# A change to a kernel

A Trainium2 kernel in Tile for eight cores. Each change is traced through the code before it is run; then its result is given, and at the end why.

## The inputs

From the reference program:

~~~python
kernel_name = 'mk_vit_tower_cls_d1_tok_img1024_r4_56a1a1'
~~~

The reference program's inputs, by name, type and shape, before any split over the cores:

~~~text
x: bfloat16 [8, 256, 64, 2]
cls_tok: bfloat16 [1, 1, 256]
L0_tok_log_dt: bfloat16 [256]
L0_tok_inv_A_real: bfloat16 [256, 64]
L0_tok_A_imag: bfloat16 [256, 64]
L0_tok_B_ri: bfloat16 [256, 64, 2]
L0_attn_in_proj_w: bfloat16 [1024, 256]
L0_attn_conv_w: bfloat16 [512, 1, 4]
L0_attn_conv_b: bfloat16 [512]
L0_attn_x_proj_w: bfloat16 [33, 512]
L0_attn_dt_proj_w: bfloat16 [512, 1]
L0_attn_dt_proj_b: bfloat16 [512]
L0_attn_A_log: bfloat16 [512, 16]
L0_attn_D: bfloat16 [512]
L0_attn_out_proj_w: bfloat16 [256, 512]
L0_attn_ln_gamma: bfloat16 [256]
L0_attn_ln_beta: bfloat16 [256]
L0_ffn_w_g: bfloat16 [256, 8]
L0_ffn_c_fc: bfloat16 [8, 256, 1024]
L0_ffn_c_proj: bfloat16 [8, 1024, 256]
~~~

## The kernel

This version passes the check below. Parts that the changes do not touch are left out, as marked.

~~~python
from contextlib import ExitStack
import numpy as np
import ml_dtypes
import concourse.bass as bass
import concourse.tile as tile
from concourse import mybir
F32 = mybir.dt.float32
BF = mybir.dt.bfloat16
ALU = mybir.AluOpType
ACT = mybir.ActivationFunctionType
ALL = ("core_a", "core_b", "hbm")
GROUPS = [list(range(8))]
L = 257
CH = [(0, 65), (65, 129), (129, 193), (193, 257)]
# ... lines 15 to 25 left out
def _tables(nc):
# ... lines 27 to 37 left out
    return dict(
# ... lines 39 to 41 left out
        iota8=nc.inline_tensor(np.broadcast_to(np.arange(8, dtype=np.float32), (128, 8)).copy(), name="c_iota8"),
# ... lines 43 to 47 left out
def _body(tc, ins, outs):
    nc = tc.nc
    out = outs[0]
    V, S, G, T, D = nc.vector, nc.scalar, nc.gpsimd, nc.tensor, nc.sync
    tb = _tables(nc)
    with ExitStack() as es:
        cst = es.enter_context(tc.sbuf_pool(name="cst", bufs=1))
        wrk = es.enter_context(tc.sbuf_pool(name="wrk", bufs=2))
        wp = es.enter_context(tc.sbuf_pool(name="wp", bufs=1, side="right"))
        ps2 = es.enter_context(tc.psum_pool(name="ps2", bufs=2))
        ps1 = es.enter_context(tc.psum_pool(name="ps1", bufs=1))
        fp_ = tc.sbuf_pool(name="fp", bufs=1, side="right")
        fpool = fp_.__enter__()
        kp = tc.sbuf_pool(name="kp", bufs=1)
        kpool = kp.__enter__()
        def bank(tag):
            pool = ps1 if tag in ("py", "pz") else ps2
# ... lines 65 to 70 stand in the diff
        S.dma_start(out=xk[:], in_=ins["x"].rearrange("(j c) h n r -> (c h) j (n r)", j=2))
        D.dma_start(out=prm[:, 128:256], in_=ins["L0_tok_B_ri"][:, :, :].rearrange("h n r -> h (n r)"))
        def cw_(shape, dt, name):
# ... lines 74 to 80 stand in the diff
        D.dma_start(out=alog[:], in_=ins["L0_attn_A_log"][:, :].rearrange("(t p) n -> p t n", p=128))
        xpw = cw_([33, 512], BF, "xpw")
        D.dma_start(out=xpw[:], in_=ins["L0_attn_x_proj_w"][:, :])
        rows = cw_([1, 3, 512], BF, "rows")
        D.dma_start(out=rows[:, 0, :], in_=ins["L0_attn_conv_b"][:].rearrange("(o d) -> o d", o=1))
        D.dma_start(out=rows[:, 1, :], in_=ins["L0_attn_dt_proj_w"][:, :].rearrange("d o -> o d"))
        D.dma_start(out=rows[:, 2, :], in_=ins["L0_attn_dt_proj_b"][:].rearrange("(o d) -> o d", o=1))
        clsr = cw_([1, 256], BF, "clsr")
        D.dma_start(out=clsr[:], in_=ins["cls_tok"][0])
        wo = cw_([128, 2, 512], BF, "wo")
        D.dma_start(out=wo[:], in_=ins["L0_attn_out_proj_w"][:, :].rearrange("(t p) d -> p t d", p=128))
        dsk = cw_([128, 4], BF, "dsk")
        D.dma_start(out=dsk[:], in_=ins["L0_attn_D"][:].rearrange("(t p) -> p t", p=128))
        gbb = cst.tile([128, 2, 256], BF, name="gbb")
        D.dma_start(out=gbb[:, 0, :], in_=ins["L0_attn_ln_gamma"][:].rearrange("(o d) -> o d", o=1).to_broadcast([128, 256]))
        D.dma_start(out=gbb[:, 1, :], in_=ins["L0_attn_ln_beta"][:].rearrange("(o d) -> o d", o=1).to_broadcast([128, 256]))
        wgb = cw_([128, 2, 8], BF, "wgb")
        D.dma_start(out=wgb[:], in_=ins["L0_ffn_w_g"][:, :].rearrange("(t p) e -> p t e", p=128))
        sele = cst.tile([16, 8], BF, name="sele")
        D.dma_start(out=sele[:], in_=tb["sele"][:])
        s2 = cst.tile([16, 16], F32, name="s2")
        D.dma_start(out=s2[:], in_=tb["s2"][:])
        iota8 = cst.tile([128, 8], F32, name="iota8")
        D.dma_start(out=iota8[:], in_=tb["iota8"][:])
        pid = nc.sync.partition_id()
        rkm = cst.tile([16, 8], F32, name="rkm")
# ... lines 107 to 114 left out
        ones_f = kpool.tile([128, 128], F32, name="ones_f")
        G.memset(ones_f[:], 1.0)
        ident = cst.tile([128, 128], F32, name="ident")
        identb = cst.tile([128, 128], BF, name="identb")
        def diag(dst, src, n):
            G.affine_select(out=dst, in_=src.unsqueeze(2).to_broadcast([128, n, 128]),
                            pattern=[[0, n], [-1, 128]], compare_op=ALU.is_equal, fill=0.0,
                            base=0, channel_multiplier=1)
        diag(identb[:].unsqueeze(1), ones_f[:, 0:1], 1)
        diag(ident[:].unsqueeze(1), ones_f[:, 0:1], 1)
        eps = cst.tile([128, 1], F32, name="eps")
        G.memset(eps[:], 1e-5)
        onesr = cst.tile([1, L], BF, name="onesr")
        G.memset(onesr[:], 1.0)
# ... lines 129 to 143 stand in the diff
        cwh = kt([128, 16], "cwh")
        G.tensor_scalar_mul(cwh[:], cw[:].rearrange("p t k -> p (t k)"), 0.5)
        dconv = kt([128, 16, 128], "dconv", BF)
        for i in range(4):
            diag(dconv[:, 4 * i:4 * i + 4], cwh[:, 4 * i:4 * i + 4], 4)
        pq = bank("mm")
# ... lines 150 to 159 stand in the diff
        for hh in range(2):
            o = slice(64 * hh, 64 * hh + 64)
            for j in range(2):
# ... lines 163 to 170 stand in the diff
        zz = kt([128, 2, 16], "zz")
        V.tensor_mul(zz[:], z[:], z[:])
        sm = kt([128, 16], "sm")
        V.tensor_add(sm[:], zz[:, 0], zz[:, 1])
        den = kt([128, 16], "den")
        V.scalar_tensor_tensor(den[:], z[:, 0], -2.0, sm[:], ALU.mult, ALU.add)
        V.tensor_scalar_add(den[:], den[:], 1.0)
        rden = kt([128, 16], "rden")
        V.reciprocal(rden[:], den[:])
        V.tensor_scalar(sm[:], sm[:], -1.0, 1.0, ALU.mult, ALU.add)
        da = kt([128, 2, 16], "da")
# ... lines 182 to 188 stand in the diff
        S.mul(halfI[:], ident[:], 0.5)
        An = cst.tile([128, 4, NS], F32, name="An")
        S.activation(An[:], alog[:], ACT.Exp)
        dA_w = cst.tile([128, 4 * NS, 128], BF, name="dA_w")
        dD = cst.tile([128, 4, 128], BF, name="dD")
        def dA_diag(ts_):
            for t in ts_:
                diag(dA_w[:, t * NS:(t + 1) * NS], An[:, t], NS)
        hb = fpool.tile([1, 512], BF, name="hb")
        S.mul(hb[:], rows[:, 0, :], 0.5)
        dtb = fpool.tile([1, 512], BF, name="dtb")
# ... lines 200 to 239 stand in the diff
            def __init__(self, E, h0, nh, w):
                self.E, self.h0, self.nh = E, h0, nh
                self.Pl = kt([128, 2, nh, 33], "Pl" + w)
                self.Pr = kt([128, 2, nh, 64], "Pr" + w, F32R)
                self.t = kt([128, 2, 2, nh, 32], "t" + w)
                self.G01 = kt([128, 2, nh, 2, 8], "G01" + w)
                self.Gr = kt([128, 2, nh, 4, 8], "Gr" + w, F32R)
                self.t2 = kt([128, 2, 2, nh, 16], "t2" + w)
                self.hi = kt([128, 4, 2, nh], "hi" + w)
            def cmul(self, dst, src, m, n, conj=False, t=None):
                E, nh = self.E, self.nh
                t = self.t if t is None else t
                ta = t[:, 0, :, :, 0:n]
                tb_ = t[:, 1, :, :, 0:n]
                bc = lambda r: m[:, r].unsqueeze(2).unsqueeze(1).to_broadcast([128, 2, nh, n])
                E.tensor_tensor(ta, src, bc(0), ALU.mult)
                E.tensor_tensor(tb_, src, bc(1), ALU.mult)
                s0, s1 = (ALU.add, ALU.subtract) if conj else (ALU.subtract, ALU.add)
                E.tensor_tensor(dst(0), ta[:, 0], tb_[:, 1], s0)
                E.tensor_tensor(dst(1), ta[:, 1], tb_[:, 0], s1)
            def square(self, dst, src):
                E, nh = self.E, self.nh
                a, b = self.hi[:, 2], self.hi[:, 3]
                E.tensor_tensor(a, src, src[:, 0:1].to_broadcast([128, 2, nh]), ALU.mult)
                E.tensor_tensor(b[:, 0], src[:, 1], src[:, 1], ALU.mult)
                E.tensor_tensor(dst[:, 0], a[:, 0], b[:, 0], ALU.subtract)
                E.tensor_scalar_mul(dst[:, 1], a[:, 1], 2.0)
            def g0(self):
                hs_ = slice(self.h0, self.h0 + self.nh)
                self.cmul(lambda r: self.G01[:, r, :, 0, :], xs[:, :, hs_], B2[:, :, hs_], 8)
            def powers(self):
                E, P = self.E, self.Pl
                hs_ = slice(self.h0, self.h0 + self.nh)
# ... lines 273 to 280 left out
            def last(self):
                E, nh, P = self.E, self.nh, self.Pl
                t2 = self.t[:, :, :, :, 0:31]
                bc = lambda m, r, n: m[:, r].unsqueeze(2).unsqueeze(1).to_broadcast([128, 2, nh, n])
                E.tensor_tensor(t2[:, 0], P[:, :, :, 1:32], bc(P[:, :, :, 32], 0, 31), ALU.mult)
                self.square(self.hi[:, 0], P[:, :, :, 32])
                E.tensor_tensor(t2[:, 1], P[:, :, :, 1:32], bc(P[:, :, :, 32], 1, 31), ALU.mult)
                self.cmul(lambda r: self.G01[:, r, :, 1, :], self.G01[:, :, :, 0, :], self.hi[:, 0], 8, conj=True, t=self.t2)
                self.square(self.hi[:, 1], self.hi[:, 0])
                E.tensor_tensor(self.Pr[:, 0, :, 33:64], t2[:, 0, 0], t2[:, 1, 1], ALU.subtract)
# ... lines 291 to 298 stand in the diff
                    hp = self.h0 // 2 + j
                    if True:
                        o = slice(64 * hh, 64 * hh + 64)
                        for r in range(2):
                            T.matmul(pk[hh][:, 64 * hp:64 * hp + 64],
                                     lhsT=self.Pr[o, r, 2 * j:2 * j + 2, :].rearrange("p h b -> p (h b)"),
                                     rhs=self.Gr[o, r, 2 * j:2 * j + 2].rearrange("p h a c -> p (h a c)"),
                                     start=(r == 0), stop=(r == 1))
        cg = Chain(G, 12, 4, "g")
# ... lines 308 to 315 stand in the diff
            cv.mms(hh)
            cg.mms(hh)
        ks = kt([128, 32, 16], "ks")
        for hh in range(2):
            for q in range(2):
                o = slice(64 * q, 64 * q + 64)
                (V.tensor_copy if hh == 0 else S.copy)(
                    ks[o, :, 8 * hh:8 * hh + 8].rearrange("p ac h -> p h ac"),
                    pk[hh][o].rearrange("p (h q ac) -> p h q ac", h=8, q=2)[:, :, q])
        ptr = bank("mm")
        for a in range(4):
            T.transpose(ptr[:, 128 * a:128 * a + 128], ks[:, 8 * a:8 * a + 8].rearrange("p c h -> p (c h)"), ident[:])
        kts = kt([128, 2, 4, 64], "kts")
# ... lines 329 to 334 stand in the diff
            (recv,) = cc.sems
            inc = cc.remote_dma_broadcast_einops(
                kall[:].rearrange("p q d -> p (q d)"), kts[:].rearrange("p q a b -> p (q a b)"),
                remote_sem=recv, rearrange="R (S h) f -> S (R h) f", sizes={"S": 8})
# ... lines 339 to 360 stand in the diff
        for q in range(2):
            V.bn_stats(st6[:, q], kall[:, q])
            V.bn_aggr(mv[:, q], st6[:, q])
        rs = fpool.tile([128, 2], F32, name="rs")
        S.activation(rs[:], mv[:, :, 1], ACT.Ln, bias=eps[:])
        S.activation(rs[:], rs[:], ACT.Exp, scale=-0.5)
        S.preload_act_table_set("exp_and_others")
        for q in range(2):
            V.tensor_scalar(tok[:, q, 0], kall[:, q], mv[:, q, 0:1], rs[:, q:q + 1], ALU.subtract, ALU.mult)
        pxn = bank("mm")
        for q in range(2):
            for t in range(2):
                T.transpose(pxn[:, 256 * q + 128 * t:256 * q + 128 * t + 128],
                            tok[:, q, 0, 128 * t:128 * t + 128], ident[:])
        pxv_ = pxn[:].rearrange("p (q t k) -> p t k q", q=2, t=2)
        S.copy(xnb[:, :, 4:68].rearrange("p t (k q) -> p t k q", q=2), pxv_[:, :, 0:32])
        V.tensor_copy(xnb[:, :, 68:260].rearrange("p t (k q) -> p t k q", q=2), pxv_[:, :, 32:128])
        G.tensor_tensor(tok[:, :, 1], kall[:], gbb[:, 1:2, :].to_broadcast([128, 2, 256]), ALU.add)
        for c in range(4):
            for q in range(2):
                r0 = 1 if c == 0 else 0
                D.dma_start(out=tokq[r0 + q:r0 + q + 63:2, c], in_=tok[32 * c:32 * c + 32, q])
        kp.__exit__(None, None, None)
        sp_ = tc.sbuf_pool(name="sp", bufs=1, reuse_waits="tile")
        spool = sp_.__enter__()
        xc = cst.tile([128, 4, L], BF, name="xc")
        gz = cst.tile([128, 4, L], BF, name="gz")
        dt = cst.tile([128, 4, L], BF, name="dt")
        u = cst.tile([128, 4, L], BF, name="u")
        xd = cst.tile([32, L], BF, name="xd")
        def group_banks(n):
            k = 512 // n
            if k >= 4:
                b = bank("h1")
                return [(b[:, n * i:n * i + n]) for i in range(4)], [(0, 4, b[:, 0:4 * n].rearrange("p (t l) -> p t l", t=4))]
# ... lines 396 to 402 stand in the diff
                es_ = slice(128 * i, 128 * i + 128)
                T.matmul(blk[i], lhsT=hb[:, es_], rhs=onesr[:, 0:n], start=True, stop=False)
                for k in range(4):
                    for kk in range(2):
                        T.matmul(blk[i], lhsT=wc[:, kk, k, es_], rhs=xnb[:, kk, k + l0:k + l1],
                                 start=False, stop=(k == 3 and kk == 1))
# ... lines 409 to 431 stand in the diff
                S.activation(ab[:], g, ACT.Abs)
# ... lines 433 to 439 stand in the diff
                for (a, b, g, ab) in fin:
                    V.tensor_tensor(u[:, a:b, l0:l1], dt[:, a:b, l0:l1], xc[:, a:b, l0:l1], ALU.mult)
            return done
        def front_z(l0, l1):
            n = l1 - l0
            blk, grp = group_banks(n)
            for i in range(4):
                for kk in range(2):
                    T.matmul(blk[i], lhsT=wz[:, kk, 128 * i:128 * i + 128], rhs=xnb[:, kk, 3 + l0:3 + l1],
                             start=(kk == 0), stop=(kk == 1))
            fin = []
            for (a, b, g) in grp:
                th = fpool.tile([128, b - a, n], F32, name="thz", tag="thz", bufs=2)
                S.activation(th[:], g, ACT.Tanh)
                fin.append((gz[:, a:b, l0:l1], th[:], g))
            def done():
                for (o_, th, g) in fin:
                    V.scalar_tensor_tensor(o_, th, 1.0, g, ALU.add, ALU.mult)
            return done
# ... lines 459 to 465 left out
        def bc_store():
            D.dma_start(out=scr.rearrange("c r l -> r c l"), in_=xd[:, 65:257].rearrange("r (c l) -> r c l", c=3))
        def bc_load(c):
            for g in range(2):
                D.dma_start(out=bcs[c % 2][:, g, :, 2:66],
                            in_=scr[c - 1:c, 16 * g:16 * g + 16].to_broadcast([128, NS, 64]))
        def prep_bc0(g, ev):
            l0, l1 = CH[0]
            bc = bcs[0]
            for a in range(2):
                p_ = bank("sc")
                for k in range(8):
                    r_ = 16 * g + 8 * a + k
                    T.matmul(p_[:, 64 * k:64 * k + 64], lhsT=identb[0:32, r_:r_ + 1].to_broadcast([32, 128]),
                             rhs=xd[:, 1:65], start=True, stop=True)
                ev(bc[:, g, 8 * a:8 * a + 8, 2:66], p_[:].rearrange("p (n l) -> p n l", l=64))
            if g == 0:
                p_ = bank("mm")
                T.matmul(p_[:, 0:32], lhsT=xd[:, 0:1].to_broadcast([32, 128]), rhs=identb[0:32, 0:32],
                         start=True, stop=True)
                V.tensor_copy(bc[:, :, :, 1], p_[:, 0:32].rearrange("p (g n) -> p g n", g=2))
        def prep_dA(c, t):
            l0, l1 = CH[c]
            dA = dAs[(4 * c + t) % NB]
            for a in range(2):
                p_ = bank("sc")
                for k in range(8):
                    T.matmul(p_[:, 64 * k:64 * k + 64], lhsT=dA_w[:, t * NS + 8 * a + k, :],
                             rhs=dt[:, t, l1 - 64:l1], start=True, stop=True)
                S.activation(dA[:, 8 * a:8 * a + 8, 2:66], p_[:].rearrange("p (n l) -> p n l", l=64), ACT.Exp)
        def prep_dB(c, t, E=G):
            l0, l1 = CH[c]
            q0 = l1 - 64
            dB, bc = dBs[(4 * c + t) % NDB], bcs[c % 2]
            E.tensor_tensor(dB[:, :, 2:66], u[:, t, q0:l1].unsqueeze(1).to_broadcast([128, NS, 64]),
                            bc[:, 0, :, 2:66], ALU.mult)
            if c == 0:
                E.tensor_tensor(dB[:, :, 1:2], u[:, t, 0:1].unsqueeze(1).to_broadcast([128, NS, 1]),
                                bc[:, 0, :, 1:2], ALU.mult)
        def carry(c, t):
            if c:
                s_ = 4 * c + t
                G.tensor_copy(dBs[s_ % NDB][:, :, 1:2], hs[(s_ - 4) % 5][:, :, 65:66])
        chs = {}
        def scan(c, t):
            s_ = 4 * c + t
            flat = lambda x: x[:].rearrange("p a b -> p (a b)")
            h, bc = hs[s_ % 5], bcs[c % 2]
            V.tensor_tensor_scan(flat(h), flat(dAs[s_ % NB]), flat(dBs[s_ % NDB]), 0.0, ALU.mult, ALU.add)
        def cmulh(c, t):
            s_ = 4 * c + t
            h, bc = hs[s_ % 5], bcs[c % 2]
            chh = wrk.tile([128, NS, 66], BF, name="chh")
            V.tensor_tensor(chh[:, :, 2:66], h[:, :, 2:66], bc[:, 1, :, 2:66], ALU.mult)
            if c == 0:
                V.tensor_tensor(chh[:, :, 1:2], h[:, :, 1:2], bc[:, 1, :, 1:2], ALU.mult)
            chs[s_] = chh
        def reduce_n(c, t):
            l0, l1 = CH[c]
            n = l1 - l0
            if t == 0:
                pys[c] = bank("py")
            o_ = pys[c][:, n * t:n * t + n]
            chh = chs.pop(4 * c + t)
            T.matmul(o_, lhsT=dD[:, t, :], rhs=xc[:, t, l0:l1], start=True, stop=False)
            for k in range(NS):
                T.matmul(o_, lhsT=identb[:], rhs=chh[:, k, (1 if c == 0 else 2):66], start=False, stop=(k == NS - 1))
# ... lines 533 to 564 left out
        def tail2c(c):
# ... lines 566 to 570 left out
            p_ = bank("mm")
# ... lines 572 to 574 left out
        def tail3(c, ev):
# ... lines 576 to 582 left out
            for t in range(2):
                T.matmul(pl[0:n, 0:8], lhsT=x3T[:, t], rhs=wg[:, t], start=(t == 0), stop=(t == 1))
            st[c] = pl
        def tail3b(c, E):
            l0, l1 = CH[c]
# ... lines 588 to 593 left out
            E.tensor_tensor(dl[0:n], m8[0:n, 1:2], m8[0:n, 0:1], ALU.subtract)
# ... lines 595 to 597 left out
        def tail4(c, E):
            l0, l1 = CH[c]
            n = l1 - l0
            dl, i8f = st.pop(c)
            thr_ = wrk.tile([65, 1], F32, name="thr_")
            S.activation(thr_[0:n], dl[0:n], ACT.Tanh, scale=0.5)
            pp = wrk.tile([65, 2], F32, name="pp")
            E.tensor_scalar(pp[0:n, 0:1], thr_[0:n], -0.5, 0.5, ALU.mult, ALU.add)
            E.tensor_scalar(pp[0:n, 1:2], thr_[0:n], 0.5, 0.5, ALU.mult, ALU.add)
            mwt = wrk.tile([65, 2, 16], F32, name="mwt")
            for k in range(2):
                E.tensor_scalar(mwt[0:n, 0, 8 * k:8 * k + 8], iota8[0:n], i8f[0:n, k:k + 1], None, ALU.is_equal)
                E.tensor_scalar(mwt[0:n, 1, 8 * k:8 * k + 8], iota8[0:n], i8f[0:n, k:k + 1], pp[0:n, k:k + 1],
                                ALU.is_equal, ALU.mult)
            st[c] = mwt
        def tail5(c, ev):
            l0, l1 = CH[c]
            n = l1 - l0
            mwt = st.pop(c)
            pm = bank("mm")
            for k in range(2):
                T.transpose(pm[0:16, 66 * k:66 * k + n], mwt[0:n, k, :], ident[0:n, 0:n])
            ev(mw[:, :, l0:l1], pm[0:16, 0:132].rearrange("p (k l) -> p k l", k=2)[:, :, 0:n])
        def expert(c, e):
            l0, l1 = CH[c]
            n = l1 - l0
            g_ = wrk.tile([128, 8, n], BF, name="g_", tag="g_")
            fs = 8 if n * 8 <= 512 else 4
            for f0 in range(0, 8, fs):
                p_ = bank("h1")
                for f in range(fs):
                    for t in range(2):
                        T.matmul(p_[:, n * f:n * f + n], lhsT=fcw[e][:, t, 128 * (f0 + f):128 * (f0 + f) + 128],
                                 rhs=xt[:, t, l0:l1], start=(t == 0), stop=(t == 1))
# ... lines 632 to 638 stand in the diff
            if e % 2 == 0:
                pzs[c] = bank("pz")
            pz = pzs[c]
            for m in range(2):
                w = 2 * (e % 2) + m
# ... lines 644 to 649 stand in the diff
        def moe(c, es_):
            for e in es_:
                expert(c, e)
                if e > 0:
                    proj(c, e - 1)
# ... lines 655 to 660 stand in the diff
            G.memset(t_[:, :, 0:2], 0.0)
# ... lines 662 to 730 stand in the diff
            if c < 3:
# ... lines 732 to 770 stand in the diff
        zer = ep.tile([16, L], F32, name="zer")
        G.memset(zer[:], 0.0)
        cum = ep.tile([16, L], F32, name="cum")
        V.tensor_tensor_scan(cum[:], mw[:, 0, :], zer[:], 0.0, ALU.add, ALU.add)
        cnt = cst.tile([16, 1], F32, name="cnt")
        V.tensor_copy(cnt[:], cum[:, L - 1:L])
        call = cst.tile([16, 8, 1], F32, name="call")
        with tc.collective(replica_groups=GROUPS, shared_outs=[call[:]], sems=1) as cc:
# ... lines 779 to 785 stand in the diff
        T.matmul(po[0:16, 0:8], lhsT=ident[0:16, 0:16], rhs=cm[:], start=True, stop=False)
        T.matmul(po[0:16, 0:8], lhsT=s2[:], rhs=call[:].rearrange("p r o -> p (r o)"), start=False, stop=True)
        off = cst.tile([16, 1], F32, name="off")
        V.tensor_reduce(off[:], po[0:16, 0:8], mybir.AxisListType.X, ALU.add)
        thr = cst.tile([16, 1], F32, name="thr")
        V.tensor_scalar(thr[:], off[:], -1.0, CAP, ALU.mult, ALU.add)
        wk = cst.tile([16, L], BF, name="wk")
        V.scalar_tensor_tensor(wk[:], cum[:], thr[:], mw[:, 1, :], ALU.is_le, ALU.mult)
        def weights(c):
            l0, l1 = CH[c]
            n = l1 - l0
            wbc = ep.tile([128, 8, 66], BF, name="wbc", tag="wbc", bufs=2)
            for a in range(2):
                pw = bank("sc")
                for e in range(4):
                    T.matmul(pw[:, n * e:n * e + n], lhsT=sele[:, 4 * a + e:4 * a + e + 1].to_broadcast([16, 128]),
# ... lines 802 to 820 stand in the diff
                inc = cc.remote_dma_broadcast_einops(fa[:], fo[:], remote_sem=recv, repeat="R p f -> S p R f")
# ... lines 822 to 828 stand in the diff
~~~

## The check

Each version is built for the chip and then run in the instruction-level simulator with its race detector on. The run must end, and the outputs must be finite and agree with the reference within bounds. A version can fail by a data race, a semaphore race, a deadlock, NaN or inf, wrong values, a read of memory that it has not written, or a refusal by the build. The simulator fills memory that was never written with NaN and refuses most reads of bytes that still belong to an earlier tile. Tile gives a tile its slot at its first write; tiles of one tag take their slots in the order in which the code first writes them, while other ready work may be reordered; a deadlock over slots is found when the kernel is built.

## Change 1, to the kernel above

~~~diff
--- before.py
+++ after.py
@@ -65,6 +65,7 @@
             return pool.tile([128, 512], F32, name=tag, tag=tag)
         prm = kpool.tile([32, 257], BF, name="prm")
         xk = kpool.tile([128, 2, 128], BF, name="xk")
+        S.preload_act_table_set("exp_and_others")
         D.dma_start(out=prm[:, 256:257], in_=ins["L0_tok_log_dt"][:].rearrange("(h o) -> h o", o=1))
         D.dma_start(out=prm[:, 0:64], in_=ins["L0_tok_inv_A_real"][:, :])
         S.dma_start(out=prm[:, 64:128], in_=ins["L0_tok_A_imag"][:, :])
@@ -74,7 +75,6 @@
             return kpool.tile(shape, dt, name=name)
         cw = cw_([128, 4, 4], BF, "cw")
         S.dma_start(out=cw[:], in_=ins["L0_attn_conv_w"][:, :, :].rearrange("(t p) o k -> p t (o k)", p=128))
-        S.preload_act_table_set("exp_and_others")
         wi = cw_([128, 8, 256], BF, "wi")
         D.dma_start(out=wi[:], in_=ins["L0_attn_in_proj_w"][:, :].rearrange("(t p) d -> p t d", p=128))
         alog = cw_([128, 4, NS], BF, "alog")
@@ -129,15 +129,15 @@
         def newton(var, p, k, pool, tag, E=None):
             E = E or V
             t_ = pool.tile([128, 4], F32, name="nw" + tag, tag="nw" + tag)
-            ve, y, a = t_[0:p, 0:1], t_[0:p, 1:2], t_[0:p, 2:3]
+            ve, y, a, hv = (t_[0:p, i:i + 1] for i in range(4))
             I32 = mybir.dt.int32
             V.tensor_scalar_add(ve, var, 1e-5)
             V.tensor_scalar(y.bitcast(I32), ve.bitcast(I32), 1, None, ALU.logical_shift_right)
+            E.tensor_scalar(hv, ve, -0.5, None, ALU.mult)
             E.tensor_scalar(y.bitcast(I32), y.bitcast(I32), -1.0, float(0x5F3759DF), ALU.mult, ALU.add)
             for _ in range(2):
-                E.tensor_scalar(a, ve, y, y, ALU.mult, ALU.mult)
-                E.tensor_scalar(a, a, -0.5, 1.5, ALU.mult, ALU.add)
-                E.tensor_tensor(y, y, a, ALU.mult)
+                E.tensor_scalar(a, hv, y, y, ALU.mult, ALU.mult)
+                E.tensor_scalar(y, a, 1.5, y, ALU.add, ALU.mult)
             return y
         def kt(shape, name, dt=F32):
             return kpool.tile(shape, dt, name=name)
@@ -150,10 +150,17 @@
         pqv = pq[:, 0:80].rearrange("p (q h) -> p q h", q=5)
         srcs = [prm[:, 256:257].to_broadcast([32, 64]), prm[:, 0:64], prm[:, 64:128], prm[:, 128:256:2],
                 prm[:, 129:256:2]]
-        for q, s_ in enumerate(srcs):
-            for hh in range(2):
-                o = slice(64 * hh, 64 * hh + 64)
-                T.matmul(pqv[o, q, :], lhsT=s_, rhs=identb[0:32, 16 * hh:16 * hh + 16], start=True, stop=True)
+        pq2 = bank("sc")
+        pqw = pq2[:, 0:32].rearrange("p (q h) -> p q h", q=2)
+        def params(qs, dst):
+            for i, q in enumerate(qs):
+                for hh in range(2):
+                    o = slice(64 * hh, 64 * hh + 64)
+                    T.matmul(dst[o, i, :], lhsT=srcs[q], rhs=identb[0:32, 16 * hh:16 * hh + 16], start=True, stop=True)
+        params(range(3), pqv)
+        et = kt([128, 2, 16], "et")
+        S.activation(et[:], pqv[:, 0:2], ACT.Exp)
+        params(range(3, 5), pqw)
         px = bank("mm")
         pxv = px[:, 0:256].rearrange("p (r h c) -> p r h c", r=2, h=16)
         idv = identb[:].rearrange("p (c q h) -> p q h c", c=4, q=2)
@@ -163,8 +170,6 @@
                 for r in range(2):
                     T.matmul(pxv[o, r, :, 4 * j:4 * j + 4], lhsT=xk[:, j, r::2], rhs=idv[:, hh],
                              start=True, stop=True)
-        et = kt([128, 2, 16], "et")
-        S.activation(et[:], pqv[:, 0:2], ACT.Exp)
         z = kt([128, 2, 16], "z")
         V.scalar_tensor_tensor(z[:, 0], et[:, 1], -0.5, et[:, 0], ALU.mult, ALU.mult)
         V.scalar_tensor_tensor(z[:, 1], pqv[:, 2], 0.5, et[:, 0], ALU.mult, ALU.mult)
@@ -182,7 +187,7 @@
         V.tensor_mul(da[:, 0], sm[:], rden[:])
         V.scalar_tensor_tensor(da[:, 1], z[:, 1], -2.0, rden[:], ALU.mult, ALU.mult)
         B2 = kt([128, 2, 16], "B2")
-        S.mul(B2[:], pqv[:, 3:5], 2.0)
+        S.mul(B2[:], pqw, 2.0)
         xs = kt([128, 2, 16, 8], "xs")
         S.copy(xs[:], pxv[:])
         halfI = kt([128, 128], "halfI", BF)
@@ -200,40 +205,6 @@
         S.copy(dtb[:], rows[:, 2, :])
         wg = cst.tile([128, 2, 8], F32, name="wg")
         S.copy(wg[:], wgb[:])
-        wc = fpool.tile([128, 2, 4, 512], BF, name="wc")
-        wz = fpool.tile([128, 2, 512], BF, name="wz")
-        for et_ in range(4):
-            for kk in range(2):
-                p_ = bank("h1")
-                T.matmul(p_[:], lhsT=wi[:, et_, 128 * kk:128 * kk + 128],
-                         rhs=dconv[:, 4 * et_:4 * et_ + 4, :], start=True, stop=True)
-                S.copy(wc[:, kk, :, 128 * et_:128 * et_ + 128], p_[:].rearrange("p (k e) -> p k e", k=4))
-        xpT = cst.tile([128, 4, 32], BF, name="xpT")
-        p_ = bank("h1")
-        for t in range(4):
-            T.matmul(p_[:, 32 * t:32 * t + 32], lhsT=xpw[:, 128 * t:128 * t + 128],
-                     rhs=identb[0:33, 1:33], start=True, stop=True)
-        S.copy(xpT[:], p_[:, 0:128].rearrange("p (t m) -> p t m", t=4))
-        cmp_ = fpool.tile([128, 4, 512], BF, name="cmp_")
-        for t in range(4):
-            p_ = bank("h1")
-            T.matmul(p_[:], lhsT=xpw[0:1, 128 * t:128 * t + 128], rhs=rows[:, 1, :], start=True, stop=True)
-            S.copy(cmp_[:, t, :], p_[:])
-        for kk in range(2):
-            p_ = bank("h1")
-            for et_ in range(4):
-                T.matmul(p_[:, 128 * et_:128 * et_ + 128], lhsT=wi[:, 4 + et_, 128 * kk:128 * kk + 128],
-                         rhs=halfI[:], start=True, stop=True)
-            S.copy(wz[:, kk, :], p_[:])
-        woT = cst.tile([128, 4, 256], BF, name="woT")
-        for j in range(2):
-            p_ = bank("h1")
-            for t in range(2):
-                for m in range(2):
-                    T.matmul(p_[:, 256 * t + 128 * m:256 * t + 128 * m + 128],
-                             lhsT=wo[:, m, 128 * (2 * j + t):128 * (2 * j + t) + 128], rhs=identb[:],
-                             start=True, stop=True)
-            S.copy(woT[:, 2 * j:2 * j + 2, :], p_[:].rearrange("p (t m) -> p t m", t=2))
         pk = [bank("sc"), bank("sc")]
         F32R = mybir.dt.float32r
         class Chain:
@@ -291,8 +262,9 @@
                 E.tensor_tensor(self.Pr[:, 1, :, 33:64], t2[:, 0, 1], t2[:, 1, 0], ALU.add)
                 self.cmul(lambda r: self.Gr[:, r, :, 2:4, :].rearrange("p h a c -> p h (a c)"),
                           self.G01[:].rearrange("p r h a c -> p r h (a c)"), self.hi[:, 1], 16, conj=True, t=self.t2)
-            def round(self):
+            def round_p(self):
                 S.copy(self.Pr[:, :, :, 0:33], self.Pl[:])
+            def round_g(self):
                 S.copy(self.Gr[:, :, :, 0:2, :], self.G01[:])
             def mms(self, hh):
                 for j in range(self.nh // 2):
@@ -308,8 +280,52 @@
         cv = Chain(V, 0, 12, "v")
         for ch in (cg, cv):
             ch.powers()
+        wc = fpool.tile([128, 2, 4, 512], BF, name="wc")
+        wz = fpool.tile([128, 2, 512], BF, name="wz")
+        for et_ in range(4):
+            for kk in range(2):
+                p_ = bank("h1")
+                T.matmul(p_[:], lhsT=wi[:, et_, 128 * kk:128 * kk + 128],
+                         rhs=dconv[:, 4 * et_:4 * et_ + 4, :], start=True, stop=True)
+                S.copy(wc[:, kk, :, 128 * et_:128 * et_ + 128], p_[:].rearrange("p (k e) -> p k e", k=4))
+        for ch in (cg, cv):
+            ch.round_p()
+        xpT = cst.tile([128, 4, 32], BF, name="xpT")
+        p_ = bank("h1")
+        for t in range(4):
+            T.matmul(p_[:, 32 * t:32 * t + 32], lhsT=xpw[:, 128 * t:128 * t + 128],
+                     rhs=identb[0:33, 1:33], start=True, stop=True)
+        S.copy(xpT[:], p_[:, 0:128].rearrange("p (t m) -> p t m", t=4))
+        cmp_ = fpool.tile([128, 4, 512], BF, name="cmp_")
+        for t in range(4):
+            p_ = bank("h1")
+            T.matmul(p_[:], lhsT=xpw[0:1, 128 * t:128 * t + 128], rhs=rows[:, 1, :], start=True, stop=True)
+            S.copy(cmp_[:, t, :], p_[:])
+        for ch in (cg, cv):
             ch.last()
-            ch.round()
+        for ch in (cg, cv):
+            ch.round_g()
+        warm = ps1.tile([128, 512], F32, name="warm", tag="pz")
+        def keep_warm(k, rhs=None):
+            for _ in range(k):
+                T.matmul(warm[:], lhsT=identb[:], rhs=dconv[:, 0:4, :] if rhs is None else rhs, start=True, stop=True)
+        keep_warm(5)
+        tokq = cst.tile([65, 4, 2, 256], F32, name="tokq")
+        xnb = fpool.tile([128, 2, L + 3], BF, name="xnb")
+        G.memset(xnb[:, :, 0:3], 0.0)
+        cst6 = kt([1, 6], "cst6")
+        cmv = kt([1, 2], "cmv")
+        V.bn_stats(cst6[:], clsr[:])
+        V.bn_aggr(cmv[:], cst6[:])
+        crs = newton(cmv[:, 1:2], 1, 1, kpool, "c")
+        V.tensor_scalar(tokq[0:1, 0, 0], clsr[:], cmv[:, 0:1], crs, ALU.subtract, ALU.mult)
+        G.tensor_tensor(tokq[0:1, 0, 1], clsr[:], gbb[0:1, 1, :], ALU.add)
+        xclsb = kt([1, 256], "xclsb", BF)
+        V.tensor_copy(xclsb[:], tokq[0:1, 0, 0])
+        p_ = bank("h1")
+        for t in range(2):
+            T.matmul(p_[:, t:t + 1], lhsT=xclsb[:, 128 * t:128 * t + 128], rhs=onesr[:, 0:1], start=True, stop=True)
+        S.copy(xnb[:, :, 3], p_[:, 0:2])
         G.tensor_scalar_mul(An[:], An[:], -1.0)
         dA_diag(range(2))
         for hh in range(2):
@@ -329,6 +345,21 @@
         for q in range(2):
             (V.tensor_copy if q == 0 else S.copy)(
                 kts[:, q], ptr[:].rearrange("p (a q b) -> p q a b", a=4, q=2)[:, q])
+        for kk in range(2):
+            p_ = bank("h1")
+            for et_ in range(4):
+                T.matmul(p_[:, 128 * et_:128 * et_ + 128], lhsT=wi[:, 4 + et_, 128 * kk:128 * kk + 128],
+                         rhs=halfI[:], start=True, stop=True)
+            S.copy(wz[:, kk, :], p_[:])
+        woT = cst.tile([128, 4, 256], BF, name="woT")
+        for j in range(2):
+            p_ = bank("h1")
+            for t in range(2):
+                for m in range(2):
+                    T.matmul(p_[:, 256 * t + 128 * m:256 * t + 128 * m + 128],
+                             lhsT=wo[:, m, 128 * (2 * j + t):128 * (2 * j + t) + 128], rhs=identb[:],
+                             start=True, stop=True)
+            S.copy(woT[:, 2 * j:2 * j + 2, :], p_[:].rearrange("p (t m) -> p t m", t=2))
         S.preload_act_table_set("natural_log_exp_and_others")
         kall = fpool.tile([128, 2, 256], F32, name="kall")
         with tc.collective(replica_groups=GROUPS, shared_outs=[kall[:]], sems=1) as cc:
@@ -339,22 +370,7 @@
             cc.wait_inc(recv, inc, acquire=[kall[:]])
         dA_diag(range(2, 4))
         diag(dD[:], dsk[:], 4)
-        tokq = cst.tile([65, 4, 2, 256], F32, name="tokq")
-        xnb = fpool.tile([128, 2, L + 3], BF, name="xnb")
-        G.memset(xnb[:, :, 0:3], 0.0)
-        cst6 = kt([1, 6], "cst6")
-        cmv = kt([1, 2], "cmv")
-        V.bn_stats(cst6[:], clsr[:])
-        V.bn_aggr(cmv[:], cst6[:])
-        crs = newton(cmv[:, 1:2], 1, 1, kpool, "c")
-        V.tensor_scalar(tokq[0:1, 0, 0], clsr[:], cmv[:, 0:1], crs, ALU.subtract, ALU.mult)
-        G.tensor_tensor(tokq[0:1, 0, 1], clsr[:], gbb[0:1, 1, :], ALU.add)
-        xclsb = kt([1, 256], "xclsb", BF)
-        V.tensor_copy(xclsb[:], tokq[0:1, 0, 0])
-        p_ = bank("h1")
-        for t in range(2):
-            T.matmul(p_[:, t:t + 1], lhsT=xclsb[:, 128 * t:128 * t + 128], rhs=onesr[:, 0:1], start=True, stop=True)
-        S.copy(xnb[:, :, 3], p_[:, 0:2])
+        keep_warm(6, kall[:, 0].bitcast(BF))
         tok = fpool.tile([128, 2, 2, 256], F32, name="tok")
         st6 = fpool.tile([128, 2, 6], F32, name="st6")
         mv = fpool.tile([128, 2, 2], F32, name="mv")
@@ -396,7 +412,7 @@
             b = [bank("h1"), bank("h1")]
             return ([b[i // 2][:, n * (i % 2):n * (i % 2) + n] for i in range(4)],
                     [(2 * j, 2 * j + 2, b[j][:, 0:2 * n].rearrange("p (t l) -> p t l", t=2)) for j in range(2)])
-        def front_xc(l0, l1):
+        def front_xc(l0, l1, tanh=True):
             n = l1 - l0
             blk, grp = group_banks(n)
             for i in range(4):
@@ -409,23 +425,35 @@
             fin = []
             for (a, b, g) in grp:
                 th = fpool.tile([128, b - a, n], F32, name="th", tag="th", bufs=2)
-                S.activation(th[:], g, ACT.Tanh)
+                if tanh:
+                    S.activation(th[:], g, ACT.Tanh)
+                else:
+                    S.activation(th[:], g, ACT.Exp, scale=-2.0)
+                    S.activation(th[:], th[:], ACT.Ln, bias=1.0)
+                    S.activation(th[:], th[:], ACT.Exp, scale=-1.0)
                 fin.append((xc[:, a:b, l0:l1], th[:], g))
             def done():
                 for (o_, th, g) in fin:
-                    V.scalar_tensor_tensor(o_, th, 1.0, g, ALU.add, ALU.mult)
+                    if tanh:
+                        V.scalar_tensor_tensor(o_, th, 1.0, g, ALU.add, ALU.mult)
+                    else:
+                        V.scalar_tensor_tensor(o_, th, 2.0, g, ALU.mult, ALU.mult)
             return done
         def front_dt(l0, l1):
             n = l1 - l0
+            def xd_():
+                p_ = bank("mm")
+                for t in range(4):
+                    T.matmul(p_[0:32, 0:n], lhsT=xpT[:, t], rhs=xc[:, t, l0:l1], start=(t == 0), stop=(t == 3))
+                S.copy(xd[:, l0:l1], p_[0:32, 0:n])
+            if l0:
+                xd_()
             blk, grp = group_banks(n)
             for i in range(4):
                 ts_ = slice(128 * i, 128 * i + 128)
                 T.matmul(blk[i], lhsT=dtb[:, ts_], rhs=onesr[:, 0:n], start=True, stop=False)
                 for k in range(4):
                     T.matmul(blk[i], lhsT=cmp_[:, k, ts_], rhs=xc[:, k, l0:l1], start=False, stop=(k == 3))
-            p_ = bank("mm")
-            for t in range(4):
-                T.matmul(p_[0:32, 0:n], lhsT=xpT[:, t], rhs=xc[:, t, l0:l1], start=(t == 0), stop=(t == 3))
             fin = []
             for (a, b, g) in grp:
                 ab = fpool.tile([128, b - a, n], F32, name="ab", tag="th", bufs=2)
@@ -433,7 +461,8 @@
                 S.activation(ab[:], ab[:], ACT.Exp, scale=-1.0)
                 S.activation(ab[:], ab[:], ACT.Ln, bias=1.0)
                 fin.append((a, b, g, ab))
-            S.copy(xd[:, l0:l1], p_[0:32, 0:n])
+            if l0 == 0:
+                xd_()
             def done():
                 for (a, b, g, ab) in fin:
                     V.scalar_tensor_tensor(dt[:, a:b, l0:l1], g, 0.0, ab[:], ALU.max, ALU.add)
@@ -632,7 +661,7 @@
                 S.activation(g_[:, f0:f0 + fs], p_[:, 0:fs * n].rearrange("p (f l) -> p f l", l=n), ACT.Gelu)
             gs[(c, e)] = g_
         gs, pzs = {}, {}
-        def proj(c, e):
+        def proj(c, e, store=True):
             l0, l1 = CH[c]
             n = l1 - l0
             g_ = gs.pop((c, e))
@@ -644,6 +673,8 @@
                 for f in range(8):
                     T.matmul(pz[:, n * w:n * w + n], lhsT=pjw[e][:, f, 128 * m:128 * m + 128], rhs=g_[:, f],
                              start=(f == 0), stop=(f == 7))
+            if e % 2 == 1 and not store:
+                return pz
             if e % 2 == 1:
                 S.copy(Y[:, e - 1:e + 1, :, c, 0:n].rearrange("p e m l -> p (e m) l"),
                        pz[:, 0:4 * n].rearrange("p (w l) -> p w l", w=4))
@@ -655,6 +686,7 @@
                 if e == 7:
                     proj(c, 7)
         xc0 = front_xc(0, 65)
+        keep_warm(3)
         xc0()
         S.preload_act_table_set("natural_log_exp_and_others")
         for t_ in dAs:
@@ -662,69 +694,76 @@
         for t_ in dBs:
             G.memset(t_[:, :, 0:2], 0.0)
         dt0 = front_dt(0, 65)
+        keep_warm(5)
         dt0()
         prep_bc0(0, V.tensor_copy)
         prep_dA(0, 0)
         prep_dB(0, 0, V)
         prep_bc0(1, S.copy)
-        for t in range(1, 4):
+        for t in range(1, 3):
             prep_dA(0, t)
             prep_dB(0, t)
-        S.preload_act_table_set("exp_and_others")
+        xc1 = front_xc(65, 257, tanh=False)
+        prep_dA(0, 3)
+        prep_dB(0, 3)
         scan(0, 0)
         cmulh(0, 0)
-        xc1 = front_xc(65, 257)
         reduce_n(0, 0)
         scan(0, 1)
+        cmulh(0, 1)
         xc1()
-        cmulh(0, 1)
-        z0 = front_z(0, 65)
-        z1 = front_z(65, 257)
-        S.preload_act_table_set("natural_log_exp_and_others")
         reduce_n(0, 1)
-        scan(0, 2)
-        z0()
-        cmulh(0, 2)
-        z1()
         dt1 = front_dt(65, 257)
         bc_store()
+        bc_load(1)
+        scan(0, 2)
+        cmulh(0, 2)
         reduce_n(0, 2)
+        dt1()
         scan(0, 3)
-        dt1()
-        bc_load(1)
+        cmulh(0, 3)
         for e in range(2, 5):
             load_expert(e)
         bc_load(2)
         for e in range(5, 8):
             load_expert(e)
-        fp_.__exit__(None, None, None)
-        tp = es.enter_context(tc.sbuf_pool(name="tp", bufs=1, side="right", reuse_waits="tile"))
-        h2t = tp.tile([65, 4, 256], F32, name="h2t")
-        xt = tp.tile([128, 2, L], BF, name="xt")
-        mw = tp.tile([16, 2, L], F32, name="mw")
-        Y = tp.tile([128, 8, 2, 4, 66], BF, name="Y")
-        cmulh(0, 3)
         for t in range(4):
             prep_dA(1, t)
             carry(1, t)
             prep_dB(1, t)
-        reduce_n(0, 3)
+            if t == 0:
+                z0 = front_z(0, 65)
+                reduce_n(0, 3)
+        S.preload_act_table_set("gelu_and_others")
+        z1 = front_z(65, 257)
         for c in range(1, 4):
             p = c - 1
             scan(c, 0)
+            if c == 1:
+                z0()
             tail1(p)
             cmulh(c, 0)
+            if c == 1:
+                z1()
+                fp_.__exit__(None, None, None)
+                tp = es.enter_context(tc.sbuf_pool(name="tp", bufs=1, side="right", reuse_waits="tile"))
+                h2t = tp.tile([65, 4, 256], F32, name="h2t")
+                xt = tp.tile([128, 2, L], BF, name="xt")
+                mw = tp.tile([16, 2, L], F32, name="mw")
+                Y = tp.tile([128, 8, 2, 4, 66], BF, name="Y")
+            reduce_n(c, 0)
             if p > 0:
                 moe(p - 1, range(2, 4))
                 tail5(p - 1, S.copy)
-            reduce_n(c, 0)
             tail2a(p, G)
             scan(c, 1)
             tail2b(p, G)
             cmulh(c, 1)
             if p > 0:
-                moe(p - 1, range(4, 8))
+                moe(p - 1, range(4, 6))
             reduce_n(c, 1)
+            if p > 0:
+                moe(p - 1, range(6, 8))
             scan(c, 2)
             tail2c(p)
             cmulh(c, 2)
@@ -732,39 +771,41 @@
                 prep_dA(c + 1, 0)
                 prep_dA(c + 1, 1)
             tail3(p, S.copy)
+            reduce_n(c, 2)
             if c < 3:
                 prep_dA(c + 1, 2)
                 prep_dA(c + 1, 3)
-            reduce_n(c, 2)
-            if c < 3:
                 for t in range(3):
                     carry(c + 1, t)
                     prep_dB(c + 1, t)
             scan(c, 3)
+            cmulh(c, 3)
             tail3b(p, G)
-            cmulh(c, 3)
             if c < 3:
                 carry(c + 1, 3)
                 prep_dB(c + 1, 3)
                 if c == 1:
                     bc_load(3)
-            moe(p, range(0, 2))
-            tail4(p, G)
-            reduce_n(c, 3)
-        moe(2, range(2, 3))
+                moe(p, range(0, 1))
+                reduce_n(c, 3)
+                tail4(p, G)
+                moe(p, range(1, 2))
+            else:
+                moe(p, range(0, 2))
+                reduce_n(c, 3)
+                tail4(p, G)
+                moe(p, range(2, 3))
         tail1(3)
+        moe(2, range(3, 5))
         tail5(2, S.copy)
-        moe(2, range(3, 4))
         tail2a(3, V)
         tail2b(3, V)
-        moe(2, range(4, 6))
         tail2c(3)
-        moe(2, range(6, 7))
+        moe(2, range(5, 8))
         tail3(3, V.tensor_copy)
-        moe(2, range(7, 8))
         tail3b(3, V)
         tail4(3, V)
-        moe(3, range(0, 1))
+        moe(3, range(0, 2))
         tail5(3, V.tensor_copy)
         sp_.__exit__(None, None, None)
         ep = es.enter_context(tc.sbuf_pool(name="ep", bufs=1, reuse_waits="tile"))
@@ -779,7 +820,7 @@
             (recv,) = cc.sems
             inc = cc.remote_dma_broadcast_einops(call[:], cnt[:], remote_sem=recv, repeat="R p f -> S p R f")
             cc.wait_inc(recv, inc, acquire=[call[:]])
-        moe(3, range(1, 4))
+        moe(3, range(2, 4))
         cm = cst.tile([16, 8], F32, name="cm")
         V.tensor_tensor(cm[:], call[:].rearrange("p r o -> p (r o)"), rkm[:], ALU.mult)
         po = bank("mm")
@@ -802,19 +843,36 @@
                              rhs=wk[:, l0:l1], start=True, stop=True)
                 V.tensor_copy(wbc[:, 4 * a:4 * a + 4, 0:n], pw[:, 0:4 * n].rearrange("p (e l) -> p e l", l=n))
             return wbc
-        def combine(c, wbc):
-            l0, l1 = CH[c]
-            n = l1 - l0
-            yw = ep.tile([128, 8, 2, n], BF, name="yw", tag="yw", bufs=2)
+        pfs = {}
+        def accum(c, yw, e0, ne):
+            l0, l1 = CH[c]
+            n = l1 - l0
+            if e0 == 0:
+                pfs[c] = bank("mm")
             for m in range(2):
-                V.tensor_tensor(yw[:, :, m, :], Y[:, :, m, c, 0:n], wbc[:, :, 0:n], ALU.mult)
-            pf = bank("mm")
+                for e in range(ne):
+                    T.matmul(pfs[c][0:n, 128 * m:128 * m + 128], lhsT=yw[:, e, m, :], rhs=identb[:],
+                             start=(e0 + e == 0 and m == 0), stop=(e0 + e == 7), skip_group_check=True)
+        def combine(c, wbc, e0=0, ne=8):
+            l0, l1 = CH[c]
+            n = l1 - l0
+            yw = ep.tile([128, ne, 2, n], BF, name="yw", tag="yw", bufs=2)
             for m in range(2):
-                ms = slice(128 * m, 128 * m + 128)
-                for e in range(8):
-                    T.matmul(pf[0:n, ms], lhsT=yw[:, e, m, :], rhs=identb[:], start=(e == 0), stop=(e == 7))
+                V.tensor_tensor(yw[:, :, m, :], Y[:, e0:e0 + ne, m, c, 0:n], wbc[:, e0:e0 + ne, 0:n], ALU.mult)
+            accum(c, yw, e0, ne)
+        def proj_w(c, e, wbc):
+            l0, l1 = CH[c]
+            n = l1 - l0
+            pz = proj(c, e, store=False)
+            yw = ep.tile([128, 2, 2, n], BF, name="yw2", tag="yw2", bufs=2)
+            V.tensor_tensor(yw[:], pz[:, 0:4 * n].rearrange("p (e m l) -> p e m l", e=2, m=2),
+                            wbc[:, e - 1:e + 1, 0:n].unsqueeze(2).to_broadcast([128, 2, 2, n]), ALU.mult)
+            accum(c, yw, e - 1, 2)
+        def send(c):
+            l0, l1 = CH[c]
+            n = l1 - l0
             fo = ep.tile([n, 256], BF, name=f"fo{c}")
-            V.tensor_tensor(fo[:], pf[0:n, 0:256], h2t[0:n, c], ALU.add)
+            V.tensor_tensor(fo[:], pfs[c][0:n, 0:256], h2t[0:n, c], ALU.add)
             fa = ep.tile([n, 8, 256], BF, name=f"fa{c}")
             with tc.collective(replica_groups=GROUPS, shared_outs=[fa[:]], sems=1) as cc:
                 (recv,) = cc.sems
@@ -822,7 +880,21 @@
                 cc.wait_inc(recv, inc, acquire=[fa[:]])
             D.dma_start(out=out[:, l0:l1, :].rearrange("b t d -> t b d"), in_=fa[:])
         combine(0, weights(0))
+        expert(3, 4)
+        proj(3, 3)
         combine(1, weights(1))
-        moe(3, range(4, 8))
-        combine(2, weights(2))
-        combine(3, weights(3))
+        send(0)
+        expert(3, 5)
+        send(1)
+        w3 = weights(3)
+        combine(3, w3, 0, 4)
+        proj(3, 4)
+        expert(3, 6)
+        proj_w(3, 5, w3)
+        w2 = weights(2)
+        expert(3, 7)
+        proj(3, 6)
+        proj_w(3, 7, w3)
+        send(3)
+        combine(2, w2)
+        send(2)
~~~

### Trace

1. The hunks, in order.
 - Preload moves earlier (ACT table only).
 - `newton`: `hv` in column 3 of `t_`, with fewer operations.
 - `params`: queries 3 and 4 go to `pq2`, tag "sc"; `et` moves up.
 - The `wc`, `xpT`, `cmp_`, `wz` and `woT` blocks move later; `round` is split into `round_p` and `round_g`.
 - `warm` (ps1, tag "pz") and `keep_warm` are new. The cls block (`tokq`, `xnb`, `newton`) moves up. `keep_warm(6, kall...)` is added.
 - `front_xc` gains `tanh=False`; `front_dt` gains `xd_`.
 - `proj` gains `store`. Main schedule: `keep_warm(3)` and `keep_warm(5)`, `front_z` later, `fp_` exit at c == 1, moe ranges split.
 - Tail: `accum`, `proj_w`, `send`, tags "yw" and "yw2", `pfs` in "mm".

2. `newton`. Does the algebra hold? hv = -0.5·ve, a = hv·y·y, y = (a+1.5)·y: the same Newton step. `t_` is [128, 4], so four one-column views fit. The in-place update has one element per partition, with the scalar on the same partitions.

3. `pq2` and `pk`. Tag "sc" has two slots: `pq2` takes one, `pk[0]` the other, and `pk[1]` needs `pq2` free. Its last reader is `S.mul(B2[:], pqw, 2.0)`, which precedes the chain's matmuls and does not depend on them. No cycle. Every matmul there is a single start/stop write, so clearing bits harms no group.

4. `front_xc(tanh=False)`. g is x/2. Exp(-2g), Ln(1+·), Exp(-·) gives sigmoid(x); `th * 2.0 * g` is x·sigmoid(x), equal to (tanh(x/2)+1)·x/2. Values agree.

5. "h1" and "th". For n = 192, `group_banks` takes two h1 banks, and `front_xc` and `front_dt` each take two "th" tiles. `xc1()` frees them before `front_dt(65, 257)` takes two more, and `dt1()` frees those before `front_z`. z0 (n = 65) takes one bank; z1 takes two, so its second waits for `z0()`. That vector instruction follows `scan(1,0)`, whose inputs come from `prep_dA(1,0)`, `carry` and `prep_dB`, all issued before z1. No cycle; "thz" behaves likewise.

6. "py" and `chh`. `reduce_n(0, 3)` lies in the t == 0 trip, `tail1(0)` follows, then `reduce_n(1, 0)` takes the single "py" bank. For c = 3, `reduce_n(3,3)` precedes `tail1(3)`. `chh` has two slots and each `cmulh` is reduced before the second one after it. `h2t`, `xt`, `mw` and `Y` are now bound after `tail1(0)`; the body of `tail1` is left out.

7. moe order. Chunk 0: experts 0, then 1, then 2–3, 4–5, 6–7. Chunk 2: 0–1, 2, 3–4, 5–7. Chunk 3: 0–1, 2–3, then `expert(3,4)`, `proj(3,3)`, `expert(3,5)`, `proj(3,4)`, `expert(3,6)`, `proj_w(3,5)`, `expert(3,7)`, `proj(3,6)`, `proj_w(3,7)`. Never more than two live `g_`; each `gs.pop` finds its key.

8. `accum`. Does a missing start for m = 1 add onto stale data? Only e = 0, m = 0 has start. The Trainium skill's PSUM page states that such a matmul clears the bits of the whole 2 KiB bank on the quadrants written. Columns 128–255 therefore overwrite first, then add. `pfs[0]` and `pfs[1]` fill both "mm" slots; `send(0)` is issued before `pfs[3]` opens and `send(1)` before `pfs[2]`. `combine(3, w3, 0, 4)` reads Y for experts 0–3, stored by `proj(3,1)` and `proj(3,3)`. `proj_w` has one PSUM input and one SBUF input. Closed.

9. `warm`. It uses "pz", and `proj` takes that tag only after the last `keep_warm(5)`. The first `proj` matmul has start set, so old contents do not matter. Call by call, which operand is read?
 - `keep_warm(5)`: `rhs` is None, so `dconv[:, 0:4, :]`, inside the life of kp.
 - `keep_warm(6, kall[:, 0].bitcast(BF))`: 256 fp32 become 512 bf16, in fpool, still open. Low halves of fp32 words can be NaN patterns as bf16; the products stay in `warm`, which nothing reads. Whether an intermediate NaN is refused cannot be read from the code.
 - `keep_warm(3)` after `front_xc(0, 65)` and `keep_warm(5)` after `front_dt(0, 65)`: `rhs` is None again, so `dconv`.

10. Is `dconv` still alive at the last two calls? `dconv = kt([128, 16, 128], "dconv", BF)`, and `kt` returns `kpool.tile(...)`. Before them stand `kp.__exit__(None, None, None)` and `sp_ = tc.sbuf_pool(name="sp", bufs=1, reuse_waits="tile")`. The pool was closed, and sp opens on the same left side over its space. Of the matmul's operands, `identb` is in cst, still open; `dconv` is in kp, closed. Before the change no printed line reads `dconv` past the exit: its consumer was the `wc` block.

11. What do those bytes hold? dconv covers 4096 bytes per partition, and the first four rows read are 1024. Ahead of it in kp lie about 12 KiB (`wi` 4096, `rows` 3072, `wo` 2048, `xpw` 1024, and smaller tiles). sp is the scan stage's pool: an h or dB tile with 16×66 bf16 takes 2112 bytes, a bc tile 4224, and five h slots plus rings pass 17 KiB if they live there. Their declarations are left out, so the exact tile over dconv cannot be named.

12. Does anything order this? `for t_ in dBs: G.memset(t_[:, :, 0:2], 0.0)` and its dA twin come between the two calls, so in the code new owners' writes stand ahead of `keep_warm(5)`. `reuse_waits="tile"` makes new tiles wait on the old tiles' accesses. A release depending on all accessors, late ones included, could hold the new writers back behind the matmuls, and the kernel would survive. If release counts only uses up to the exit, the late reads touch bytes that are no longer dconv's.

13. Weighing. Arithmetic, PSUM slots and tail ordering close. The open fault is reading `dconv` twice after its pool closed, on every schedule. The likely first symptom is a refused read of bytes that belong to another tile; a build refusal or a race is the alternative, and a release covering late accessors would allow a pass. The NaN patterns in step 9 rank below.

Verdict before the run: it reads memory that it has not written, or goes out of bounds (chance of passing: 32 in 100).

### Result

The version produced NaN or inf.

~~~text
concourse.bass_interp.WorkerFailure: Worker process crashed during simulation: 1 (exit code 1), 2 (exit code 1), 3 (exit code 1), 5 (exit code 1), 6 (exit code 1), 8 (exit code 1)
Worker 1 raised bass_rust.NonfiniteError: kall_514 has 123 nan elements, 0.18768310546875%
(The other workers' errors are in this exception's `raised`, and on stderr.)
~~~

## Trying a fix

Step 9 found it: 123 NaN elements are 0.1877 % of 128×512, the bf16 view of kall[:, 0]. Low halves are fp32 mantissa bits; odd columns are the finite high halves, and both q rows supply 512. Step 10's late dconv reads get wc, still open in fpool.

~~~diff
--- before.py
+++ after.py
@@ -371,5 +371,5 @@
         dA_diag(range(2, 4))
         diag(dD[:], dsk[:], 4)
-        keep_warm(6, kall[:, 0].bitcast(BF))
+        keep_warm(6, kall[:].rearrange("p q d -> p (q d)").bitcast(BF)[:, 1::2])
         tok = fpool.tile([128, 2, 2, 256], F32, name="tok")
         st6 = fpool.tile([128, 2, 6], F32, name="st6")
@@ -687,5 +687,5 @@
                     proj(c, 7)
         xc0 = front_xc(0, 65)
-        keep_warm(3)
+        keep_warm(3, wc[:, 0, 0, :])
         xc0()
         S.preload_act_table_set("natural_log_exp_and_others")
@@ -695,5 +695,5 @@
             G.memset(t_[:, :, 0:2], 0.0)
         dt0 = front_dt(0, 65)
-        keep_warm(5)
+        keep_warm(5, wc[:, 0, 0, :])
         dt0()
         prep_bc0(0, V.tensor_copy)
~~~

The high half of a finite fp32 word has its exponent below all ones, so every element the six matmuls read is finite, and the 512 columns still fill warm. wc is fully written before, holds finite weights and outlives both late calls, with no added space. The risks are the stepped slice of a bitcast view and a later numerical or ordering fault that the early stop hid, for example in a left-out tail. Chance of passing: 76 in 100.

The patched version passed the check.

The run confirms that reading the odd bf16 columns of `kall` clears the refusal; the patched version was not run on a chip. It cures the fault and keeps all six matmuls. The two `wc` hunks were not tested alone, so no run shows that the late `dconv` reads were a fault or that those hunks were needed. Another mend, not run, would be `kall[:, 0].bitcast(BF)[:, 1::2]` into half of `warm`, for which `keep_warm` would have to write 256 columns instead of `warm[:]`.

## Why change 1 failed

The rule comes from the message: a non-finite value in a plain matmul's operand read on the way is refused, even where nothing reads the product. Before the change no printed line viewed `kall` as bf16. The count alone does not single out the view, since the whole float32 tile has as many elements; the patched version still reads all of it in `bn_stats` and passes.

On a chip the products would be inert and only the checker objects: nothing printed reads `warm`, and `proj` starts each "pz" column range with `start=(f == 0)`, which by the PSUM page of the Trainium skill overwrites the data.

The trace in hindsight. The forecast was right that the version fails and wrong about how: it named a read of memory not written or out of bounds, and NaN came. Step 9 found the true cause but left open whether such an operand is refused; the message settles that it is.

Step 13 is false in "The NaN patterns in step 9 rank below": they were the fault reported.

Step 3's "Every matmul there is a single start/stop write" holds for `pq2` but not for `pk`, where `mms` adds r = 1 onto r = 0. No group is harmed, because each pair is issued back to back before the next start in its bank.

The doubt of steps 10 to 13 about `dconv` after `kp.__exit__` is not settled by the runs: the failing one reported only `kall_514`, and the patched version no longer makes those late reads. So step 13's "The open fault is reading `dconv` twice after its pool closed, on every schedule" was not shown. A release covering late accessors, as step 12 allowed, would make them safe. Step 11 rested on left-out declarations.

To carry over. When a plain matmul, even a dummy one, reads the low halves of a float32 tile through a bf16 bitcast, treat them as arbitrary bit patterns and expect NaN in the operand, which this simulator refuses even if no one reads the product.
